# A change to a kernel

A Trainium2 kernel in raw Bass. Each change is traced through the code before it is run; then its result is given, and at the end why.

## The inputs

From the reference program:

~~~python
kernel_name = 'mk_recurrent_d2_jaxref_r8_d492d1'
~~~

The reference program's inputs, by name, type and shape:

~~~text
L0_attn_x: float32 [16, 256, 128]
L0_attn_A: float32 [64, 64]
L0_attn_Bw: float32 [64, 128]
L0_attn_Bb: float32 [64]
L0_attn_Cw: float32 [128, 64]
L0_attn_Cb: float32 [128]
L0_attn_Dw: float32 [128, 128]
L0_attn_Db: float32 [128]
L0_attn_W_ih: float32 [384, 128]
L0_attn_b_ih: float32 [384]
L0_attn_W_hh: float32 [384, 128]
L0_attn_b_hh: float32 [384]
L0_attn_proj_w: float32 [128, 128]
L0_attn_proj_b: float32 [128]
L0_attn_gate_w: float32 [2, 128]
L0_attn_gate_b: float32 [2]
L0_ffn_Wr: float32 [128, 8]
L0_ffn_W1: float32 [8, 128, 512]
L0_ffn_b1: float32 [8, 512]
L0_ffn_W2: float32 [8, 512, 128]
L0_ffn_b2: float32 [8, 128]
L1_attn_wq: float32 [1024, 128]
L1_attn_bq: float32 [1024]
L1_attn_wk: float32 [1024, 128]
L1_attn_bk: float32 [1024]
L1_attn_wv: float32 [1024, 128]
L1_attn_bv: float32 [1024]
L1_attn_wo: float32 [128, 1024]
L1_attn_bo: float32 [128]
L1_ffn_router_w: float32 [160, 128]
L1_ffn_expert_bias: float32 [160]
L1_ffn_w_gate: float32 [160, 64, 128]
L1_ffn_w_down: float32 [160, 128, 64]
L1_ffn_w_gate_shared: float32 [64, 128]
L1_ffn_w_down_shared: float32 [128, 64]
~~~

## The kernel

This version passes the check below. Parts that the changes do not touch are left out, as marked.

~~~python
from contextlib import ExitStack
import numpy as np
import concourse.bass as bass
from concourse import mybir
ALU = mybir.AluOpType
ACT = mybir.ActivationFunctionType
F32 = mybir.dt.float32
BF16 = mybir.dt.bfloat16
I32 = mybir.dt.int32
F32R = mybir.dt.float32r
U8 = mybir.dt.uint8
AX_X = mybir.AxisListType.X
P = 128
B, T = 16, 256
NTOK = B * T
NT = NTOK // P
NG = NTOK // 512
E0, F0 = 8, 512
FC = F0 // P
CAP0 = int(NTOK * 1.25 / E0)
# ... lines 21 to 28 left out
E1, TOPK1, F1 = 160, 8, 64
SLOT_TILES = -(-(NTOK * TOPK1 // P + E1 // 2) // 8) * 8
SLOTS = SLOT_TILES * P
NBODY = SLOT_TILES // 8
HB = B // 2
class Count:
    def __init__(self, sem):
        self.sem, self.n = sem, 0
# ... lines 37 to 40 left out
def build(nc, x, gin_w, half_w, misc_w, cols, rows, b2, w1, b1, w2,
          attn_w, attn_cols, attn_rows, router, router_row, w_gate, w_down, shared_gate, shared_down,
          jcols, sel_w, iotas, out):
    with ExitStack() as ctx:
        def sb(name, shape, dt=F32):
            return ctx.enter_context(nc.sbuf_tensor(name, shape, dt))
        def bank(name):
            return ctx.enter_context(nc.psum_tensor(name, [P, 512], F32))
        def sem(name):
            return ctx.enter_context(nc.semaphore(name))
        x_tok = sb("x_tok", [P, NT, P])
        xn_tok = sb("xn_tok", [P, NT, P])
        xnT = sb("xnT", [P, NTOK])
# ... lines 54 to 66 left out
        def sb(name, shape, dt=F32, stack=layer0):
            return stack.enter_context(nc.sbuf_tensor(name, shape, dt))
# ... lines 69 to 73 left out
        gin = sb("gin", [P, 4, B, T])
        hist_g = sb("hist_g", [P, B, T + 1])
        hist_s = sb("hist_s", [P, B, T + 1])
# ... lines 77 to 99 left out
        scr = hist_g[:, :, :].rearrange("p b t -> p (b t)")
        scr2 = hist_s[:, :, :].rearrange("p b t -> p (b t)")
        layer0.close()
        def sb(name, shape, dt=F32):
            return ctx.enter_context(nc.sbuf_tensor(name, shape, dt))
        def under(name, before, shape, dt):
            with ExitStack() as stack:
                if before:
                    stack.enter_context(nc.sbuf_tensor(name + "_before", [P, before], F32))
                return stack.enter_context(nc.sbuf_tensor(name, shape, dt))
        w_high1 = under("w_high1", NTOK, [P, 2 * HEADS * HD], F32R)
        gate1 = sb("gate1", [P, E1 * F1])
        down_stack = ExitStack()
        down1 = down_stack.enter_context(nc.sbuf_tensor("down1", [P, E1 // 2, P], F32))
        down_stack.close()
        comb = sb("comb", [P, NT, E1])
        place = sb("place", [P, NT, E1])
        w_high0 = under("w_high0", NTOK // 2, [P, 2 * HEADS * HD], F32R)
        att = sb("att", [P, NT, P])
        chosen = att[:, :, :].rearrange("p n d -> p (n d)")[:, 0:NT * E1 // 2].bitcast(BF16) \
            .rearrange("p (n e) -> p n e", e=E1)
# ... lines 121 to 126 stand in the diff
        arows = sb("arows", [P, HEADS * HD + P])
        sg_w = sb("sg_w", [P, F1])
        sd_w = sb("sd_w", [F1, P])
        place8 = sb("place8", [P, NT, TOPK1])
        slot = sb("slot", [P, NT, TOPK1], I32)
        w8 = sb("w8", [P, NT, TOPK1])
        top8 = sb("top8", [P, NT, TOPK1])
        pair_row = sb("pair_row", [1, 4 * P], U8)
        edge = sb("edge", [P, SLOT_TILES])
        iota = sb("iota", [P, P + E1 // 2])
        slot_iota, pair_iota = iota[:, 0:P], iota[:, P:P + E1 // 2]
        jcol = sb("jcol", [P, 4])
        tile_e = sb("tile_e", [P, 4])
        tile_edge = sb("tile_edge", [P, 4])
        tile_u8 = sb("tile_u8", [P, 4], U8)
        rows_g = sb("rows_g", [P, 16, P])
        small = rows_g[:, :, :].rearrange("p n d -> p (n d)")
        rT = small[:, 0:E1]
        cnt_f, cnt_inc, cnt_even, first_odd = (small[:, E1 + E1 // 2 * k:E1 + E1 // 2 * (k + 1)] for k in range(4))
        sel_f = small[:, E1:E1 + 63]
        cnt_i = small[:, 3 * E1:3 * E1 + E1 // 2].bitcast(I32)
# ... lines 148 to 154 left out
        def sb(name, shape, dt=F32, stack=attn_stack):
            return stack.enter_context(nc.sbuf_tensor(name, shape, dt))
# ... lines 157 to 169 left out
        def sb(name, shape, dt=F32):
            return ctx.enter_context(nc.sbuf_tensor(name, shape, dt))
# ... lines 172 to 179 left out
        ps_y = ctx.enter_context(nc.psum_tensor("ps_y", [P, 2, 512], F32))
        ps_t = [bank("ps_t0"), bank("ps_t1")]
        ps_r, ps_n, ps_zv, ps_rows = ps_rec[0], ps_rec[1], ps_t[0], ps_t[1]
        ps_qk, ps_v, ps_s, ps_ctx, ps_o = ps_rec[0], ps_rec[1], ps_up, ps_t[0], ps_t[1]
# ... lines 184 to 257 left out
        w_split = sem("w_split")
        xr_high = sem("xr_high")
        xr_ready = sem("xr_ready")
        qk_high = sem("qk_high")
        q_mm = sem("q_mm")
        qk_ready = sem("qk_ready")
        v_mm = sem("v_mm")
        v_ready = sem("v_ready")
        scores_done = sem("scores_done")
        max_ready = sem("max_ready")
        exp_done = sem("exp_done")
        tr_done = sem("tr_done")
        pt_copied = [sem("pt_copied0"), sem("pt_copied1")]
        pv_done = sem("pv_done")
        normed = sem("normed")
        ctxt_done = sem("ctxt_done")
        ctxT_ready = sem("ctxT_ready")
        out_done = sem("out_done")
        o_evicted = sem("o_evicted")
        weights_done = sem("weights_done")
        acc1_used = sem("acc1_used")
        own_ready = sem("own_ready")
# ... lines 280 to 286 stand in the diff
        x_in, x_turned, xT_ready, up1_done, silu1_done, h_turned, hT_ready, down1_done, y_out, y_stored = (
            [sem(f"{name}{h}") for h in range(2)] for name in
            ("x_in", "x_turned", "xT_ready", "up1_done", "silu1_done", "h_turned", "hT_ready",
             "down1_done", "y_out", "y_stored"))
        recip_done = sem("recip_done")
        xs_dram = nc.dram_tensor("xs_dram", (SLOTS, P), F32, kind="Internal").ap()
        ys_dram = nc.dram_tensor("ys_dram", (SLOTS, P), F32, kind="Internal").ap()
        xs0_dram = nc.dram_tensor("xs0_dram", (SLOTS0 + 2 * NTOK, P), F32, kind="Internal").ap()
        ys0_dram = nc.dram_tensor("ys0_dram", (SLOTS0 + P, P), F32, kind="Internal").ap()
        pair_dram = nc.dram_tensor("pair_dram", (4 * P,), U8, kind="Internal").ap()
        par_dram = nc.dram_tensor("par_dram", (4 * P,), F32, kind="Internal").ap()
        block = ctx.enter_context(nc.Block())
        @block.sync
        def _(sp):
            xd = x.rearrange("(n p) d -> p n d", p=P)
            for c in range(4):
                sp.dma_start(x_tok[:, 8 * c:8 * c + 8, :], xd[:, 8 * c:8 * c + 8, :]).then_inc(x_loaded[c], 16)
            sp.wait_ge(zeros_ready, 1)
            with sp.Fori(0, SLOTS0 // 1024) as i:
                sp.dma_start(xs0_dram[bass.ds(i * 1024, 1024), :].rearrange("(p r) d -> p (r d)", p=P), zeros[:, :]) \
                    .then_inc(zeroed0, 16)
            sp.dma_start(ys0_dram[SLOTS0:, :], zeros[:, 0:P]).then_inc(zeroed0, 16)
            with sp.Fori(0, SLOTS // 1024) as i:
                sp.dma_start(xs_dram[bass.ds(i * 1024, 1024), :].rearrange("(p r) d -> p (r d)", p=P), zeros[:, :]) \
                    .then_inc(zeroed, 16)
            def load_unit(g):
                sp.dma_start(slots0_x[:, :, :], xs0_dram[bass.ds(g * 256, 256), :].rearrange("(s p) d -> p s d", p=P)) \
# ... lines 314 to 317 left out
            sp.sem_inc(y0_stored, 16)
            with sp.Fori(0, UNITS0 * E0) as g:
# ... lines 320 to 322 left out
                sp.dma_start(ys0_dram[bass.ds(g * 256, 256), :].rearrange("(s p) d -> p s d", p=P),
                             slots0_y[:, :, :]).then_inc(y0_stored, 16)
            sp.wait_ge(x1_ready, NG)
            sp.wait_ge(x0_in, 16 * (UNITS0 * E0 + 1))
            for dst, src in ((rT, router), (rrow, router_row), (sg_w[:, :], shared_gate),
                             (sd_w[:, :], shared_down), (aw[:, :, :], attn_w.rearrange("p (k n) -> p k n", k=4)),
# ... lines 329 to 332 left out
            sp.dma_start(gate1[:, :], w_gate).then_inc(experts_loaded, 16)
# ... lines 334 to 339 left out
            sp.wait_ge(weights_done, 2 * 128)
            sp.dma_start(down1[:, :, :], w_down.rearrange("p (k n) -> p k n", n=P)).then_inc(experts_loaded, 16)
            def load_slots(it, h):
                sp.dma_start(slots_x[:, h, :].rearrange("p (s d) -> p s d", d=P),
                             xs_dram[bass.ds(it * 1024 + h * 512, 512), :].rearrange("(s p) d -> p s d", p=P)) \
                    .then_inc(x_in[h], 16)
            for k in range(2):
                sp.wait_ge(scattered[k], 16 * NT * TOPK1 // 2)
            sp.wait_ge(o_evicted, HB)
            for h in range(2):
                load_slots(0, h)
                sp.wait_ge(x_turned[h], 1)
                load_slots(1, h)
                sp.sem_inc(y_stored[h], 16)
            with sp.Fori(0, NBODY) as it:
                for h in range(2):
                    sp.wait_ge(x_turned[h], it + 2)
                    load_slots((it + 2) % NBODY, h)
                for h in range(2):
                    sp.wait_ge(y_out[h], it + 2)
                    sp.dma_start(ys_dram[bass.ds(it * 1024 + h * 512, 512), :].rearrange("(s p) d -> p s d", p=P),
# ... lines 361 to 367 stand in the diff
            for h in range(2):
                sp.wait_ge(x_in[h], 16 * (NBODY + 2))
                sp.wait_ge(y_stored[h], 16 * (NBODY + 1))
        @block.gpsimd
        def _(pool):
            nc.gpsimd.memset(zeros[:, :], 0.0).then_inc(zeros_ready, 1)
            def load_expert(e):
                pool.dma_start(w1_sb[:, e % 2, :], w1[e]).then_inc(w1_loaded[e % 2], 16)
                pool.dma_start(w2_sb[:, e % 2, :, :], w2[e].rearrange("(c p) d -> p c d", p=P)) \
                    .then_inc(w2_loaded[e % 2], 16)
            load_expert(0)
            load_expert(1)
            pool.wait_ge(slots0_ready, 1)
            pool.wait_ge(zeroed0, 16 * (SLOTS0 // 1024 + 1))
            pool.wait_ge(rnn_ready, STEPS_RESIDENT + 1)
            for n in range(NT):
                for k in range(2):
                    if n:
                        pool.wait_ge(scattered0[k], 16 * n)
                    nc.gpsimd.indirect_dma_start(xs0_dram, bass.IndirectOffsetOnAxis(ap=slot_to[:, n, k:k + 1], axis=0),
                                                 xn_tok[:, n, :], None).then_inc(scattered0[k], 16)
# ... lines 389 to 395 left out
            for n in range(NT):
                for k, dst in enumerate((xn_tok, second)):
                    if n:
                        pool.wait_ge(gathered0[k], 16 * n)
                    nc.gpsimd.indirect_dma_start(dst[:, n, :], None, ys0_dram,
                                                 bass.IndirectOffsetOnAxis(ap=slot_from[:, n, k:k + 1], axis=0)) \
# ... lines 402 to 404 left out
            for n in range(NT):
                for k in range(TOPK1):
                    if n or k >= 2:
                        pool.wait_ge(scattered[k % 2], 16 * (n * (TOPK1 // 2) + k // 2))
                    nc.gpsimd.indirect_dma_start(xs_dram, bass.IndirectOffsetOnAxis(ap=slot[:, n, k:k + 1], axis=0),
                                                 xn_tok[:, n, :], None).then_inc(scattered[k % 2], 16)
            for h in range(2):
                pool.wait_ge(y_stored[h], 16 * (NBODY + 1))
            for i in range(NT * TOPK1):
                if i >= 16:
                    pool.wait_ge(acc1_used, i - 15)
                if i >= 3:
                    pool.wait_ge(gathered[(i - 3) % 16], 16 * ((i - 3) // 16 + 1))
                nc.gpsimd.indirect_dma_start(rows_g[:, i % 16, :], None, ys_dram,
                                             bass.IndirectOffsetOnAxis(
# ... lines 420 to 422 left out
        def _(act):
# ... lines 424 to 430 left out
            def layer_norm(layer, scratch):
                for c in range(4):
                    act.wait_ge(centred, 4 * layer + c + 1)
                    nc.scalar.activation(scratch[:, 1024 * c:1024 * c + 1024],
                                         xn_tok[:, 8 * c:8 * c + 8, :].rearrange("p n d -> p (n d)"),
                                         ACT.Square).then_inc(squared, 1)
                act.wait_ge(var_ready, layer + 1)
                nc.scalar.activation(ln_std[:, :], ln_sq[:, :], ACT.Sqrt, bias=eps_col[:, :], scale=1.0 / P) \
                    .then_inc(std_ready, 1)
            layer_norm(0, scr2)
            for g in range(NG):
                act.wait_ge(turned, g + 1)
                nc.scalar.copy(xnT[:, 512 * g:512 * g + 512], ps_t[g % 2][:, :]).then_inc(xnT_ready, 1)
# ... lines 444 to 452 left out
            nc.scalar.activation(gate[:, :, :], gate[:, :, :], ACT.Tanh, scale=0.5).then_inc(exps_ready, 1)
            def step(t):
                act.wait_ge(r_done, t + 1)
                nc.scalar.activation(th_r[:, :], ps_r[:, 0:16], ACT.Tanh, scale=0.5).then_inc(thr_ready, 1)
                act.wait_ge(zv_done, t + 1)
                nc.scalar.activation(th_zv[:, :, :].rearrange("p k b -> p (k b)"), ps_zv[:, 0:32], ACT.Tanh,
                                     scale=0.5).then_inc(thzv_ready, 1)
                act.wait_ge(sumn_ready, t + 1)
                nc.scalar.activation(cand[:, :], sumn[:, :], ACT.Tanh, scale=0.5).then_inc(cand_ready, 1)
# ... lines 462 to 464 left out
            def unit(e, g):
                for j, chunks in enumerate(((0,), (1, 2), (3,), ())):
                    step(STEPS_BEFORE + g * 4 + j)
                    for c in chunks:
# ... lines 469 to 471 left out
                        nc.scalar.activation(h_sb[:, c % 2, :], ps_up[c % 2][:, 0:256], ACT.Gelu,
                                             bias=b1_sb[:, bass.ds(e * 4 + c, 1)]).then_inc(gelu_ready, 1)
# ... lines 474 to 490 left out
            for c in range(4):
                act.wait_ge(acc_final, c + 1)
                nc.scalar.activation(gin[:, 0, :, :].rearrange("p b t -> p (b t)")[:, 1024 * c:1024 * c + 1024],
                                     xn_tok[:, 8 * c:8 * c + 8, :].rearrange("p n d -> p (n d)"), ACT.Tanh, scale=0.5) \
                    .then_inc(silu_th, 1)
            layer_norm(1, att_flat)
            for g in range(NG):
                act.wait_ge(turned, NG + g + 1)
                nc.scalar.copy(xnT[:, 512 * g:512 * g + 512], ps_t[g % 2][:, :]).then_inc(xnT_ready, 1)
# ... lines 500 to 502 left out
            for n in range(NT):
                act.wait_ge(probs1_mm, n + 1)
                nc.scalar.activation(comb[:, n, :], ps_rec[n % 2][:, 0:E1], ACT.Sigmoid).then_inc(probs1_ready, 1)
            def copy_inputs(b, x):
                nc.scalar.activation(xb[:, :], xnT[:, bass.ds((b % B) * T, T)], ACT.Identity).then_inc(xb_ready, 1)
            def inputs_high(b, x):
                nc.scalar.activation(xr[:, 0, :], xnT[:, bass.ds((b % B) * T, T)], ACT.Identity).then_inc(xr_high, 1)
            def qk_out(p, j, x, waits):
                act.wait_ge(q_mm, p + 1 + x)
                if waits:
                    act.wait_ge(scores_done, p * 2 - 2)
                nc.scalar.activation(qT[:, j % 2, 0, :], ps_qk[:, 0:T], ACT.Identity, bias=acols[:, 0, j:j + 1])
                nc.scalar.activation(kT[:, j % 2, 0, :], ps_qk[:, T:2 * T], ACT.Identity, bias=acols[:, 1, j:j + 1]) \
                    .then_inc(qk_high, 1)
            def probs_out(h, waits):
                act.wait_ge(tr_done, h + 1)
                if waits:
                    act.wait_ge(pv_done, h - 1)
                nc.scalar.copy(probsT[:, 1, :, :].rearrange("p c t -> p (c t)"), ps_y[:, 1, :]) \
                    .then_inc(pt_copied[1], 1)
            def ctx_out(p, waits):
                act.wait_ge(ctxt_done, p + 1)
# ... lines 525 to 530 stand in the diff
                    for a in range(2):
                        h = p * 2 + a
                        act.wait_ge(max_ready, h + 1)
                        if not (first and j == 0):
                            act.wait_ge(tr_done, h - 1)
                        for i in range(2):
                            nc.scalar.activation(probs[:, a, i, :], ps_s[a][:, T * i:T * i + T], ACT.Exp,
                                                 bias=negmax[:, a, i:i + 1],
                                                 accum_out=sums[:, j % 4, i, a:a + 1]).then_inc(exp_done, 1)
                        if a == 0:
                            if not (first and j == 0):
                                probs_out(h - 1, not (first and j == 1))
                            if j == PAIRS - 1:
                                copy_inputs(b + 1, x)
                            if not (first and j < 2):
                                ctx_out(p - 2, not (first and j == 2))
# ... lines 547 to 552 stand in the diff
                        act.wait_ge(x_in[h], 16 * (NBODY + 2))
                        act.wait_ge(y_stored[h], 16 * (NBODY + 1))
                inputs_high(b0, x)
                if x:
                    act.wait_ge(q_mm, b0 * PAIRS + 1 + x)
                    nc.scalar.copy(xb[:, :], xnT[:, T * b0:T * b0 + T]).then_inc(xb_ready, 1)
                else:
                    copy_inputs(0, 0)
                qk_out(b0 * PAIRS, 0, x, False)
                attend(b0, x, True)
                with act.Fori(b0 + 1, b0 + HB) as b:
                    attend(b, x, False)
                probs_out((b0 + HB) * HEADS - 1, True)
                for p in (b0 * PAIRS + HB * PAIRS - 2, b0 * PAIRS + HB * PAIRS - 1):
                    ctx_out(p, True)
            attend_half(0, 0)
            for h in range(2):
                act.sem_inc(silu1_done[h], 1)
            act.sem_inc(y_out[0], 1)
            def xT_out(it, h):
                act.wait_ge(x_turned[h], it + 1)
                nc.scalar.copy(slots_xT[:, h, :], ps_rec[h][:, :]).then_inc(xT_ready[h], 1)
            def silu(it, h):
                act.wait_ge(up1_done[h], it + 1)
                act.wait_ge(h_turned[h], it + 1)
                nc.scalar.activation(hid[:, h, :], ps_up[h][:, :], ACT.Silu).then_inc(silu1_done[h], 1)
            for h in range(2):
                xT_out(0, h)
            nc.scalar.activation(ln_std[:, 0:1], ln_std[:, 0:1], ACT.Silu)
            with act.Fori(0, NBODY) as it:
                for h in range(2):
                    silu(it, h)
                for h in range(2):
                    xT_out(it + 1, h)
                act.wait_ge(down1_done[0], it + 1)
                act.wait_ge(y_stored[0], 16 * (it + 1))
                nc.scalar.copy(slots_y[:, 0, :], ps_t[0][:, :]).then_inc(y_out[0], 1)
            for g in range(NG):
                act.wait_ge(shared_mm, g + 1)
# ... lines 592 to 601 stand in the diff
            def turn(g, layer=0):
                pe.wait_ge(xn_ready, 4 * layer + g // 2 + 1)
                if g >= 2:
                    pe.wait_ge(xnT_ready, NG * layer + g - 1)
                for s in range(4):
                    last = nc.tensor.transpose(ps_t[g % 2][:, 128 * s:128 * s + 128], xn_tok[:, 4 * g + s, :], ident)
                last.then_inc(turned, 1)
            turn(0)
            for g in range(NG):
                if g + 1 < NG:
                    turn(g + 1)
                pe.wait_ge(xnT_ready, g + 1)
                for k, dst in enumerate((ps_up[0][:, :], ps_up[1][:, :], ps_y[:, 0, :], ps_y[:, 1, :])):
                    if g:
                        pe.wait_ge(gin_act if k < 2 else gin_dve, 2 * (g - 1) + k % 2 + 1)
                    nc.tensor.matmul(dst, ginw[:, 128 * k:128 * k + 128], xnT[:, 512 * g:512 * g + 512],
                                     start=True, stop=True).then_inc(gin_mm, 1)
                for s in range(4):
                    n = 4 * g + s
                    nc.tensor.matmul(ps_rec[0][:, 10 * n:10 * n + 10], xnT[:, 128 * n:128 * n + 128], rgT,
                                     start=True, stop=False)
# ... lines 623 to 629 left out
            def keep_warm(n):
                for _ in range(n):
                    nc.tensor.matmul(ps_y[:, 1, :], warm_b[:, 0:P], warm_b[:, 0:512], start=True, stop=True)
# ... lines 633 to 673 left out
            def down(g, ep, wbuf, j):
# ... lines 675 to 678 left out
                for s in range(2):
                    last = nc.tensor.matmul(ps_y[:, 0, P * s:P * s + P], h_sb[:, j % 2, P * s:P * s + P],
# ... lines 681 to 693 left out
            pe.wait_ge(gin_act, 2 * NG)
            pe.wait_ge(gin_dve, 2 * NG)
# ... lines 696 to 715 left out
            for n in range(NT):
# ... lines 717 to 723 left out
                nc.tensor.matmul(ps_t[n % 2][:, 0:128], hist_g[:, b, 1 + 128 * h:129 + 128 * h], projT,
                                 start=True, stop=False)
                nc.tensor.matmul(ps_t[n % 2][:, 0:128], ones[0:1, :], rows_sb[0:1, 256:384],
                                 start=False, stop=True).then_inc(y_ready, 1)
            for g in range(NG):
# ... lines 729 to 731 left out
            for n in range(NT):
                pe.wait_ge(xnT_ready, NG + n // 4 + 1)
# ... lines 734 to 761 left out
            def qk_mm(b, j, p, x):
# ... lines 763 to 766 left out
                for k in range(2):
                    cols_k = slice(HEADS * HD * k + P * j, HEADS * HD * k + P * j + P)
# ... lines 769 to 783 left out
            def both_scores(j):
                for i in range(2):
                    for k, (a_, b_) in enumerate(((0, 0), (0, 1), (1, 0))):
                        for a in range(2):
                            rows_a = slice(HD * a, HD * a + HD)
# ... lines 789 to 793 left out
            def turn_probs(h, p, a, waits):
# ... lines 795 to 797 left out
                for kc in range(2):
                    for i in range(2):
                        last = nc.tensor.transpose(ps_y[:, a, T * kc + P * i:T * kc + P * i + P],
# ... lines 801 to 820 left out
            def project(p, j, b_out):
                pe.wait_ge(ctxT_ready, p + 1)
                if j == 0 and b_out is not None:
                    pe.wait_ge(o_evicted, b_out)
# ... lines 825 to 829 left out
            def attend(b, x, first):
                for j in range(PAIRS):
                    p = b * PAIRS + j
                    early = first and j == 0
# ... lines 834 to 837 left out
                    for a in range(2):
                        h = p * 2 + a
                        if not (early and a == 0):
                            turn_probs(h - 1, p - 1 + a, 1 - a, not (first and 2 * j + a - 1 < 2))
                        if not early:
                            values(h - 2, p - 1, (j - 1) % PAIRS, a, x, not (first and j == 1))
                        if a == 0:
                            if not (first and j < 2):
                                turn_ctx(p - 2, p + 1 + x)
                            qk_mm(b + (j + 1) // PAIRS, (j + 1) % PAIRS, p + 1, x)
                        else:
                            v_mm_(b + (j + 1) // PAIRS, (j + 1) % PAIRS, p + 1, x, not (first and j < 2))
                            if not (first and j < 2):
                                jo = (j - 2) % PAIRS
                                project(p - 2, jo, None if first else b)
            def attend_half(b0, x):
# ... lines 854 to 857 left out
                with pe.Fori(b0 + 1, b0 + HB) as b:
                    attend(b, x, False)
                p = (b0 + HB) * PAIRS
# ... lines 861 to 869 left out
            pe.wait_ge(o_evicted, HB)
            pe.wait_ge(v_ready, HB * PAIRS + 1)
            pe.wait_ge(qk_ready, HB * PAIRS + 1)
            for h in range(2):
                pe.sem_inc(h_turned[h], 1)
# ... lines 875 to 882 left out
            def turn_hidden(it, h):
                pe.wait_ge(silu1_done[h], it + 2)
                for s in range(4):
                    last = nc.tensor.transpose(ps_y[:, h, P * s:P * s + P], hid[:, h, P * s:P * s + P], ident)
                last.then_inc(h_turned[h], 1)
            next_word = [pe.alloc_register(f"next_word{h}") for h in range(2)]
            def load_word(it, h):
                pe.reg_load(next_word[h], words[0:1, bass.ds(it * 2 + h, 1)])
# ... lines 891 to 894 left out
            with pe.Fori(0, NBODY) as it:
# ... lines 896 to 898 left out
                    pairs.append([nc.s_assert_within((word // 256 ** s) % 128, 0, E1 // 2 - 1,
                                                     skip_runtime_bounds_check_because="the table holds pairs")
                                  for s in range(4)])
                for h in range(2):
                    pe.wait_ge(xT_ready[h], it + 1)
                    pe.wait_ge(silu1_done[h], it + 1)
                    for s in range(4):
                        last = nc.tensor.matmul(ps_up[h][:, P * s:P * s + P], slots_xT[:, h, P * s:P * s + P],
                                                gate1[:, bass.ds(pairs[h][s] * P, P)], start=True, stop=True)
                    last.then_inc(up1_done[h], 1)
                turn_hidden(it, 0)
                load_word(it + 1, 0)
                turn_slots(it + 1, 0)
                turn_hidden(it, 1)
                load_word(it + 1, 1)
                turn_slots(it + 1, 1)
                for h in range(2):
                    pe.wait_ge(hT_ready[h], it + 1)
                    pe.wait_ge(y_out[h], it + 1)
                    for s in range(4):
                        last = nc.tensor.matmul(ps_t[h][:, P * s:P * s + P], hidT[:, h, P * s:P * s + P],
# ... lines 920 to 946 stand in the diff
            def chain(ins):
                dve.wait_ge(dve_done, steps.raised_by(ins))
            def across(col, shape):
                return col.unsqueeze(len(shape) - 1).to_broadcast(shape)
            V = nc.vector
            chain(V.memset(eps_col[:, :], EPS))
            def layer_norm(layer, scratch):
                for c in range(4):
                    s = slice(8 * c, 8 * c + 8)
                    if layer == 0:
                        dve.wait_ge(x_loaded[c], 16)
                    chain(V.tensor_reduce(ln_sum[:, s], x_tok[:, s, :], AX_X, ALU.add))
                    chain(V.tensor_scalar(ln_mean[:, s], ln_sum[:, s], 1.0 / P, None, ALU.mult))
                    V.tensor_tensor(xn_tok[:, s, :], x_tok[:, s, :], across(ln_mean[:, s], [P, 8, P]), ALU.subtract) \
                        .then_inc(centred, 1)
                for c in range(4):
                    s = slice(8 * c, 8 * c + 8)
                    dve.wait_ge(squared, 4 * layer + c + 1)
                    red = V.tensor_reduce(ln_sq[:, s],
                                          scratch[:, 1024 * c:1024 * c + 1024].rearrange("p (n d) -> p n d", d=P),
                                          AX_X, ALU.add)
# ... lines 968 to 970 left out
                for c in range(4):
                    s = slice(8 * c, 8 * c + 8)
                    V.tensor_tensor(xn_tok[:, s, :], xn_tok[:, s, :], across(ln_rstd[:, s], [P, 8, P]), ALU.mult) \
# ... lines 974 to 982 left out
            for g in range(NG):
                dve.wait_ge(gin_mm, 4 * g + 3)
                V.tensor_scalar(gin[:, 2, 2 * g:2 * g + 2, :], ps_y[:, 0, :].rearrange("p (b t) -> p b t", b=2),
                                gin_bias[:, 2:3], None, ALU.add).then_inc(gin_dve, 1)
                dve.wait_ge(gin_mm, 4 * g + 4)
                V.tensor_scalar(gin[:, 3, 2 * g:2 * g + 2, :], ps_y[:, 1, :].rearrange("p (b t) -> p b t", b=2),
# ... lines 989 to 1048 left out
            dve.sem_inc(y0_out, 1)
# ... lines 1050 to 1070 left out
            def unit(e, g):
# ... lines 1072 to 1075 left out
                V.tensor_tensor(slots0_y[:, :, :], ps_y[:, 0, 0:256].rearrange("p (s d) -> p s d", d=P),
                                b2_sb[:, bass.ds(e * P, P)].unsqueeze(1).to_broadcast([P, 2, P]), ALU.add) \
# ... lines 1078 to 1088 left out
            for n in range(NT):
                dve.wait_ge(y_scaled, n + 1)
                V.scalar_tensor_tensor(out=gin[:, 2, n // 2, 128 * (n % 2):128 * (n % 2) + 128],
                                       in0=ps_t[n % 2][:, 0:128], scalar=gate[:, n, 1:2],
                                       in1=gin[:, 1, n // 2, 128 * (n % 2):128 * (n % 2) + 128],
                                       op0=ALU.mult, op1=ALU.add).then_inc(y_used, 1)
                if n >= NT // 2:
# ... lines 1096 to 1098 left out
                    for m in (2 * n - NT, 2 * n - NT + 1):
                        V.tensor_scalar(xn_tok[:, m, :], xn_tok[:, m, :], w0[:, m, 0:1], None, ALU.mult) \
                            .then_inc(first_scaled, 1)
                    for m in (2 * n - NT, 2 * n - NT + 1):
                        dve.wait_ge(first_scaled, m + 1)
                        last = V.scalar_tensor_tensor(out=xn_tok[:, m, :], in0=second[:, m, :], scalar=w0[:, m, 1:2],
                                                      in1=xn_tok[:, m, :], op0=ALU.mult, op1=ALU.add)
# ... lines 1106 to 1108 left out
            moe = xn_tok[:, :, :].rearrange("p n d -> p (n d)")
            s_all = gin[:, 2, :, :].rearrange("p b t -> p (b t)")
            x_all = x_tok[:, :, :].rearrange("p n d -> p (n d)")
            quarters = [slice(1024 * c, 1024 * c + 1024) for c in range(4)]
# ... lines 1113 to 1119 left out
            dve.wait_ge(x1_ready, NG)
# ... lines 1121 to 1186 left out
                last = V.tensor_reduce(tile_e[:, c:c + 1], junk[:, c % 2, 0:E1 // 2], AX_X, ALU.add)
            chain(last)
            chain(V.tensor_scalar(tile_e[:, :], tile_e[:, :], float(E1 // 2 - 1), None, ALU.min))
            V.tensor_copy(tile_u8[:, :], tile_e[:, :]).then_inc(table_ready, 1)
            for c in range(4):
                last = V.scalar_tensor_tensor(out=junk[:, c % 2, 0:E1 // 2], in0=pair_iota, scalar=tile_e[:, c:c + 1],
                                              in1=first_odd, op0=ALU.is_equal, op1=ALU.mult,
                                              accum_out=tile_edge[:, c:c + 1])
                chain(last)
            V.scalar_tensor_tensor(out=tile_edge[:, :], in0=jcol[:, :], scalar=-float(P), in1=tile_edge[:, :],
                                   op0=ALU.mult, op1=ALU.add).then_inc(table_ready, 1)
            chain(V.tensor_reduce(ln_sum[:, :], top8[:, :, :], AX_X, ALU.add))
            chain(V.tensor_scalar(ln_sum[:, :], ln_sum[:, :], 1e-9, None, ALU.add))
            chain(V.reciprocal(ln_mean[:, :], ln_sum[:, :]))
            def weights_of(n, k):
                if not (isinstance(n, int) and n == 0 and k < 2):
                    dve.wait_ge(weights_done, n * TOPK1 + k - 1)
                V.scalar_tensor_tensor(out=junk[:, k % 2, :], in0=place[:, n, :], scalar=place8[:, n, k:k + 1],
                                       in1=comb[:, n, :], op0=ALU.is_equal, op1=ALU.mult,
                                       accum_out=w8[:, n, k:k + 1]).then_inc(weights_done, 1)
            def add_row(m, t4, k):
# ... lines 1208 to 1219 stand in the diff
                    .then_inc(xr_ready, 1)
            def qk_low(p, j, x):
                dve.wait_ge(qk_high, p + 1 + x)
                for k, dst in enumerate((qT, kT)):
                    last = V.scalar_tensor_tensor(out=dst[:, j % 2, 1, :], in0=ps_qk[:, T * k:T * k + T],
                                                  scalar=acols[:, k, j:j + 1], in1=dst[:, j % 2, 0, :].bitcast(F32),
                                                  op0=ALU.add, op1=ALU.subtract)
                last.then_inc(qk_ready, 1)
            def values_out(p, j, x, waits):
                dve.wait_ge(v_mm, p + 1 + x)
                if waits:
                    dve.wait_ge(pv_done, p * 2 - 2)
                V.tensor_tensor(v_sb[:, j % 2, :, :], ps_v[:, 0:2 * P].rearrange("p (i d) -> p i d", i=2),
                                arows[:, P * j:P * j + P].unsqueeze(1).to_broadcast([P, 2, P]), ALU.add) \
                    .then_inc(v_ready, 1)
            def probs_out(h, waits):
                dve.wait_ge(tr_done, h + 1)
                if waits:
                    dve.wait_ge(pv_done, h - 1)
                V.tensor_copy(probsT[:, 0, :, :].rearrange("p c t -> p (c t)"), ps_y[:, 0, :]).then_inc(pt_copied[0], 1)
            def normalise(p, j, waits):
# ... lines 1241 to 1249 left out
            def output_out(b):
                dve.wait_ge(out_done, b * PAIRS + PAIRS)
                V.tensor_tensor(att[:, bass.ds(b * 2, 2), :], ps_o[:, 0:2 * P].rearrange("p (i d) -> p i d", i=2),
                                arows[:, HEADS * HD:].unsqueeze(1).to_broadcast([P, 2, P]), ALU.add) \
                    .then_inc(o_evicted, 1)
            def attend(b, x, first):
                for j in range(PAIRS):
                    p = b * PAIRS + j
                    for a in range(2):
                        dve.wait_ge(scores_done, p * 2 + a + 1)
                        V.tensor_reduce(negmax[:, a, :], ps_s[a][:, :].rearrange("p (i t) -> p i t", i=2), AX_X,
                                        ALU.max, negate=True).then_inc(max_ready, 1)
                    for k in range(4):
                        if x == 0:
                            weights_of(b * 4 + j // 2, j % 2 * 4 + k)
                        else:
                            add_row(b - HB, j // 2, j % 2 * 4 + k)
                    probs_out(p * 2, not (first and j == 0))
                    qk_low(p + 1, (j + 1) % PAIRS, x)
                    if j == PAIRS - 2:
                        inputs_low(b + 1, x)
# ... lines 1271 to 1276 stand in the diff
                inputs_low(b0, x)
                qk_low(b0 * PAIRS, 0, x)
                values_out(b0 * PAIRS, 0, x, False)
                attend(b0, x, True)
                with dve.Fori(b0 + 1, b0 + HB) as b:
                    attend(b, x, False)
                p = (b0 + HB) * PAIRS
                normalise(p - 1, (p - 1) % PAIRS, True)
                output_out(b0 + HB - 1)
            attend_half(0, 0)
            dve.wait_ge(weights_done, NT * TOPK1)
            chain(V.tensor_tensor(w8[:, :, :], w8[:, :, :], across(ln_mean[:, :], [P, NT, TOPK1]), ALU.mult))
            chain(V.tensor_scalar(w8[:, :, :], w8[:, :, :], 2.5, None, ALU.mult))
            dve.wait_ge(table_loaded, 32)
            chain(V.tensor_copy(edge[0:F1, :], par_row[0:F1, 0:SLOT_TILES]))
            chain(V.tensor_scalar(edge[F1:P, :], par_row[F1:P, 0:SLOT_TILES], -1.0, 0.5, ALU.mult, ALU.add))
            dve.sem_inc(y_out[1], 1)
            with dve.Fori(0, NBODY) as it:
                for h in range(2):
                    V.tensor_tensor(own[:, h, :].rearrange("p (s n) -> p s n", n=P),
                                    slot_iota.unsqueeze(1).to_broadcast([P, 4, P]),
                                    edge[:, bass.ds(it * 8 + h * 4, 4)].unsqueeze(2).to_broadcast([P, 4, P]),
                                    ALU.is_lt).then_inc(own_ready, 1)
                for h in range(2):
                    dve.wait_ge(h_turned[h], it + 2)
                    dve.wait_ge(own_ready, it * 2 + h + 1)
                    V.tensor_tensor(hidT[:, h, :], ps_y[:, h, :], own[:, h, :], ALU.mult).then_inc(hT_ready[h], 1)
                dve.wait_ge(down1_done[1], it + 1)
                dve.wait_ge(y_stored[1], 16 * (it + 1))
# ... lines 1306 to 1323 stand in the diff
    I = {k: np.asarray(v) for k, v in inputs.items()}
    f = np.float32
    def padT(w):
        m = np.zeros((P, P), w.dtype)
        m[:w.shape[1], :w.shape[0]] = w.T
        return m
    wih, whh = I["L0_attn_W_ih"], I["L0_attn_W_hh"]
    gin_w = np.concatenate([wih[0:128].T, wih[128:256].T, padT(I["L0_attn_Bw"]), wih[256:384].T], 1)
    cw = padT(I["L0_attn_Cw"])
    cw[64], cw[65] = I["L0_attn_Cb"], I["L0_attn_Db"]
    half_w = np.concatenate([whh[0:128].T, whh[128:256].T, whh[256:384].T, padT(I["L0_attn_A"]),
                             cw, I["L0_attn_proj_w"].T], 1)
    desc = np.tile(np.arange(8, 0, -1, dtype=f)[None], (P, 1))
    slot_base = np.tile(np.array([e * 2 * CAP0 + k * CAP0 - 1 for k in range(2) for e in range(E0)], f)[None], (P, 1))
    spare = np.array([[SLOTS0 + k * NTOK + n * P + p for n in range(NT) for k in range(2)] for p in range(P)], f)
    misc = np.concatenate([np.eye(P, dtype=f), np.triu(np.ones((P, P), f)), np.ones((P, P), f),
                           I["L0_attn_Dw"].T, desc, I["L0_ffn_Wr"], I["L0_attn_gate_w"].T, slot_base, spare], 1)
    bb = np.zeros((P, 1), f)
    bb[:64, 0] = I["L0_attn_Bb"]
    cols = np.concatenate([I["L0_attn_b_ih"].reshape(3, P).T, I["L0_attn_b_hh"].reshape(3, P).T, bb,
                           np.zeros((P, 1), f)], 1)
    rows = np.concatenate([I["L0_attn_Cb"], I["L0_attn_Db"], I["L0_attn_proj_b"], np.zeros(8, f),
                           I["L0_attn_gate_b"]])[None]
    arrays = {
        "x": I["L0_attn_x"].reshape(NTOK, P), "gin_w": gin_w, "half_w": half_w, "misc_w": misc, "cols": cols,
# ... lines 1349 to 1356 left out
        "w_down": I["L1_ffn_w_down"].reshape(E1 // 2, 2, P, F1).transpose(1, 3, 0, 2).reshape(P, -1),
        "shared_gate": I["L1_ffn_w_gate_shared"].T, "shared_down": I["L1_ffn_w_down_shared"].T,
        "jcols": np.arange(4 * P, dtype=f).reshape(P, 4), "sel_w": np.tile(np.eye(63, dtype=f)[31], (P, 1)),
        "iotas": np.concatenate([np.arange(P, dtype=f)[None] * np.where(np.arange(P) < F1, 1, -1).astype(f)[:, None],
# ... lines 1361 to 1366 left out
    out = nc.dram_tensor("out", (NTOK, P), F32, kind="ExternalOutput").ap()
    build(nc, out=out, **aps)
    r = _run(nc, [arrays], core_ids=[0])
    return r.results[0]["out"].reshape(B, T, P)
~~~

## The check

Each version is built for the chip and then run in the instruction-level simulator with its race detector on. The run must end, and the outputs must be finite and agree with the reference within bounds. A version can fail by a data race, a semaphore race, a deadlock, NaN or inf, wrong values, a read of memory that it has not written, or a refusal by the build. The simulator fills memory that was never written with NaN and refuses most reads of bytes that still belong to an earlier tile.

## Change 1, to the kernel above

~~~diff
--- before.py
+++ after.py
@@ -121,6 +121,7 @@
         att_flat = att[:, :, :].rearrange("p n d -> p (n d)")
         w_qk_high = [w_high0[:, :], w_high1[:, :]]
         hsT = gate1[:, 0:NTOK]
+        th_y = gate1[:, NTOK:NTOK + 512]
         w_low = under("w_low", 0, [P, 2 * HEADS * HD], F32R)
         aw = sb("aw", [P, 4, HEADS * HD])
         acols = sb("acols", [P, 2, PAIRS])
@@ -280,7 +281,8 @@
         shared_mm = sem("shared_mm")
         shared_ready = sem("shared_ready")
         shared_y = sem("shared_y")
-        y1_ready = sem("y1_ready")
+        y1_filled = sem("y1_filled")
+        y1_part = sem("y1_part")
         y1_silu = sem("y1_silu")
         y1_done = sem("y1_done")
         gathered = [sem(f"gathered{i}") for i in range(16)]
@@ -361,7 +363,7 @@
                                  slots_y[:, h, :].rearrange("p (s d) -> p s d", d=P)).then_inc(y_stored[h], 16)
             outd = out.rearrange("(n p) d -> p n d", p=P)
             for g in range(NG):
-                sp.wait_ge(y1_done, g + 1)
+                sp.wait_ge(y1_done, g + 2)
                 sp.dma_start(outd[:, 4 * g:4 * g + 4, :], x_tok[:, 4 * g:4 * g + 4, :]).then_inc(stored, 16)
             sp.wait_ge(stored, 16 * NG)
             sp.wait_ge(zeroed, 16 * (SLOTS // 1024))
@@ -525,6 +527,11 @@
                 if waits:
                     act.wait_ge(out_done, p)
                 nc.scalar.copy(ctxT[:, :], ps_v[:, T:2 * T]).then_inc(ctxT_ready, 1)
+            def gate_y1(m):
+                act.wait_ge(acc1_used, m * 32)
+                act.wait_ge(y1_done, m)
+                nc.scalar.activation(th_y.rearrange("p (n d) -> p n d", d=P), xn_tok[:, bass.ds(m * 4 - 4, 4), :],
+                                     ACT.Tanh, scale=0.5).then_inc(y1_silu, 1)
             def attend(b, x, first):
                 for j in range(PAIRS):
                     p = b * PAIRS + j
@@ -547,6 +554,8 @@
                             qk_out(p + 1, (j + 1) % PAIRS, x, not (first and j == 0))
                         elif j == PAIRS - 2:
                             inputs_high(b + 1, x)
+                        elif j == 2 and x and not first:
+                            gate_y1(b - HB)
             def attend_half(b0, x):
                 if x:
                     for h in range(2):
@@ -592,10 +601,7 @@
                 nc.scalar.activation(hsT[0:F1, 512 * g:512 * g + 512], ps_y[0:F1, g % 2, :], ACT.Silu) \
                     .then_inc(shared_ready, 1)
             attend_half(HB, 1)
-            for g in range(NG):
-                act.wait_ge(y1_ready, g + 1)
-                nc.scalar.activation(xn_tok[:, 4 * g:4 * g + 4, :], xn_tok[:, 4 * g:4 * g + 4, :], ACT.Silu) \
-                    .then_inc(y1_silu, 1)
+            gate_y1(NG)
         @block.tensor
         def _(pe):
             pe.wait_ge(consts_loaded, 16 * 7)
@@ -920,27 +926,33 @@
                                                 down1[:, :, :].rearrange("p k n -> p (k n)")[
                                                     :, bass.ds(pairs[h][s] * P, P)], start=True, stop=True)
                     last.then_inc(down1_done[h], 1)
+            def shared_down_mm(g):
+                pe.wait_ge(shared_ready, g + 1)
+                if g >= 2:
+                    pe.wait_ge(y1_filled, g - 1)
+                for s in range(4):
+                    n = 4 * g + s
+                    last = nc.tensor.matmul(ps_t[g % 2][:, P * s:P * s + P], hsT[0:F1, P * n:P * n + P], sd_w[:, :],
+                                            start=True, stop=True)
+                last.then_inc(shared_y, 1)
+            for h in range(2):
+                pe.wait_ge(y_out[h], NBODY + 1)
             for g in range(NG):
                 if g >= 2:
                     pe.wait_ge(shared_ready, g - 1)
                 nc.tensor.matmul(ps_y[0:F1, g % 2, :], sg_w[:, :], xnT[:, 512 * g:512 * g + 512],
                                  start=True, stop=True).then_inc(shared_mm, 1)
+                if g:
+                    shared_down_mm(g - 1)
+            shared_down_mm(NG - 1)
             pe.wait_ge(shared_ready, NG)
             for h in range(2):
                 pe.wait_ge(y_stored[h], 16 * (NBODY + 1))
                 pe.wait_ge(xT_ready[h], NBODY + 1)
                 pe.wait_ge(y_out[h], NBODY + 1)
                 pe.wait_ge(x_in[h], 16 * (NBODY + 2))
+            pe.wait_ge(y1_filled, NG)
             attend_half(HB, 1)
-            pe.wait_ge(o_evicted, B)
-            for g in range(NG):
-                if g >= 2:
-                    pe.wait_ge(y1_ready, g - 1)
-                for s in range(4):
-                    n = 4 * g + s
-                    last = nc.tensor.matmul(ps_y[:, g % 2, P * s:P * s + P], hsT[0:F1, P * n:P * n + P], sd_w[:, :],
-                                            start=True, stop=True)
-                last.then_inc(shared_y, 1)
         @block.vector
         def _(dve):
             steps = Count(dve_done)
@@ -1208,12 +1220,24 @@
                 n = m * 4 + t4
                 dve.wait_ge(gathered[(t4 % 2) * 8 + k], 16 * (m * 2 + t4 // 2 + 1))
                 row = rows_g[:, (t4 % 2) * 8 + k, :]
+                if k:
+                    dve.wait_ge(acc1_used, m * 32 + t4 * 8 + k)
+                V.scalar_tensor_tensor(out=xn_tok[:, n, :], in0=row, scalar=w8[:, n, k:k + 1],
+                                       in1=xn_tok[:, n, :], op0=ALU.mult, op1=ALU.add).then_inc(acc1_used, 1)
+            def output_part(m, k):
+                q = bass.ds(m * 4 - 4, 4)
+                th = th_y.rearrange("p (n d) -> p n d", d=P)
                 if k == 0:
-                    V.tensor_scalar(xn_tok[:, n, :], row, w8[:, n, 0:1], None, ALU.mult).then_inc(acc1_used, 1)
+                    dve.wait_ge(y1_silu, m)
+                    V.scalar_tensor_tensor(out=th, in0=th, scalar=1.0, in1=xn_tok[:, q, :],
+                                           op0=ALU.add, op1=ALU.mult).then_inc(y1_part, 1)
+                elif k == 1:
+                    dve.wait_ge(y1_part, m * 2 - 1)
+                    V.tensor_tensor(th, th, att[:, q, :], ALU.mult).then_inc(y1_part, 1)
                 else:
-                    dve.wait_ge(acc1_used, m * 32 + t4 * 8 + k)
-                    V.scalar_tensor_tensor(out=xn_tok[:, n, :], in0=row, scalar=w8[:, n, k:k + 1],
-                                           in1=xn_tok[:, n, :], op0=ALU.mult, op1=ALU.add).then_inc(acc1_used, 1)
+                    dve.wait_ge(y1_part, m * 2)
+                    V.scalar_tensor_tensor(out=x_tok[:, q, :], in0=th, scalar=0.5, in1=x_tok[:, q, :],
+                                           op0=ALU.mult, op1=ALU.add).then_inc(y1_done, 1)
             def inputs_low(b, x):
                 dve.wait_ge(xr_high, b + 1 + x)
                 V.tensor_tensor(xr[:, 1, :], xnT[:, bass.ds((b % B) * T, T)], xr[:, 0, :].bitcast(F32), ALU.subtract) \
@@ -1271,6 +1295,8 @@
                     values_out(p + 1, (j + 1) % PAIRS, x, not (first and j == 0))
                     if j == 1 and not first:
                         output_out(b - 1)
+                    if x and not first and 3 <= j <= 5:
+                        output_part(b - HB, j - 3)
                     if not (first and j == 0):
                         normalise(p - 1, (j - 1) % PAIRS, not (first and j == 1))
             def attend_half(b0, x):
@@ -1306,18 +1332,16 @@
                 V.tensor_copy(slots_y[:, 1, :], ps_t[1][:, :]).then_inc(y_out[1], 1)
             V.tensor_copy(w_qk_high[1], w_qk_high[0]).then_inc(w_split, 1)
             dve.wait_ge(w_split, 2)
+            for g in range(NG):
+                dve.wait_ge(shared_y, g + 1)
+                V.tensor_copy(xn_tok[:, 4 * g:4 * g + 4, :], ps_t[g % 2][:, :].rearrange("p (n d) -> p n d", d=P)) \
+                    .then_inc(y1_filled, 1)
+            dve.wait_ge(y1_filled, NG)
+            dve.sem_inc(y1_done, 1)
             attend_half(HB, 1)
-            for g in range(NG):
-                q = slice(4 * g, 4 * g + 4)
-                dve.wait_ge(shared_y, g + 1)
-                dve.wait_ge(acc1_used, 32 * g + 32)
-                V.tensor_tensor(xn_tok[:, q, :], xn_tok[:, q, :],
-                                ps_y[:, g % 2, :].rearrange("p (n d) -> p n d", d=P), ALU.add).then_inc(y1_ready, 1)
-            for g in range(NG):
-                q = slice(4 * g, 4 * g + 4)
-                dve.wait_ge(y1_silu, g + 1)
-                chain(V.tensor_tensor(xn_tok[:, q, :], xn_tok[:, q, :], att[:, q, :], ALU.mult))
-                V.tensor_tensor(x_tok[:, q, :], x_tok[:, q, :], xn_tok[:, q, :], ALU.add).then_inc(y1_done, 1)
+            dve.wait_ge(o_evicted, B)
+            for k in range(3):
+                output_part(NG, k)
 def kernel(**inputs):
     import concourse.bacc as _bacc
     from concourse.bass_utils import run_bass_kernel_spmd as _run
~~~

### Trace

1. The hunks in order:
 - `th_y = gate1[:, NTOK:NTOK + 512]` is a new view, columns 4096 to 4607 of gate1.
 - `y1_ready` becomes `y1_filled` and `y1_part`.
 - The SP stores of x_tok wait for `y1_done` g + 2.
 - ACT gains `gate_y1(m)`, called at j == 2, a == 1 of the second half's later trips and once at the end. Its old Silu loop goes.
 - PE does the shared down products before attention into ps_t[0/1], not after it into ps_y, and waits for `y1_filled`.
 - DVE `add_row` accumulates onto xn_tok from k = 0. `output_part` is new, called at j = 3, 4, 5.
 - The DVE tail copies ps_t into xn_tok, raises `y1_done` once, and ends with `output_part(NG, k)`.

2. Counts for `gate_y1`. Trip b = 8 + m follows 32·m add_row increments: m = 1 after trip b = 8 gives 32, and m = 7 gives 224. `y1_done` starts at 1, so m = 1 passes. Part 2 of m = 1 raises it to 2, and m = 2 passes. The final m = 8 needs 1 + 7 = 8 and 256 rows, all issued by DVE before it waits for `y1_silu` 8. No cycle appears.

3. `output_part` at m = 1: part 0 waits for `y1_silu` 1, which ACT posts at j = 2, and raises `y1_part` to 1. Part 1 waits for 1 and raises it to 2, and part 2 waits for 2. At m = 8 the values are 15 and 16. SP with g = 0 needs 2, met by m = 1. With g = 7 it needs 9 = 1 + 8. The counts agree.

4. Is att complete when part 1 reads it at j = 4? Output b - 1 is evicted at j = 1. At j = 2 PE's `project` for jo = 0 waits for `o_evicted` b, and DVE's wait for pair j = 4's `scores_done` lies behind that PE instruction. The last group is covered by `dve.wait_ge(o_evicted, B)`. This closes, which matters because the Trainium skill's VectorE page says engine order alone does not secure a read after write.

5. Bank hand-over in the shared path. PE first waits for both `y_out` counts at NBODY + 1, so the expert results have left ps_t. `shared_down_mm(2)` waits for `y1_filled` 1 before reusing ps_t[0], and `shared_down_mm(7)` waits for 6. `pe.wait_ge(y1_filled, NG)` precedes attention, where ps_ctx is ps_t[0] and ps_o is ps_t[1]. Each matmul has start=True and stop=True, writes its own 128 columns, and has no later accumulation for a cleared bit to spoil. This closes.

6. The first add_row reads xn_tok as an input. `dve.wait_ge(y1_filled, NG)` stands before `attend_half(HB, 1)`, so all 32 tiles are written. Scatters that read the old xn_tok ended before expert slot loading began, by SP's waits for `scattered`. The algebra is ((tanh(y/2) + 1)·y·att)·0.5 = silu(y)·att, then added to x_tok. Operands are SBUF fp32 on ACT and DVE, and [P, 4, 128] matches the 512 columns of th_y.

7. Who else owns gate1 columns 4096 to 4607? `w_high1 = under("w_high1", NTOK, [P, 2 * HEADS * HD], F32R)` reserves 4096 fp32 columns before w_high1, then closes its stack. `gate1 = sb("gate1", [P, E1 * F1])` is next and takes the same base with 10240 columns. So w_high1 begins at gate1 column 4096. add_row uses tile index j // 2 inside groups of four, so PAIRS is 8. With P = 128 columns per pair, HEADS·HD is 1024 and w_high1 spans gate1 columns 4096 to 6143. th_y is exactly w_high1 columns 0 to 511.

8. Is w_high1 dead by then? `w_qk_high = [w_high0[:, :], w_high1[:, :]]`, and DVE runs `V.tensor_copy(w_qk_high[1], w_qk_high[0])` just before the second half. The reason for a second copy shows in the layout: w_high0 lies 2048 columns into att, under tiles 16 to 31, which the second half overwrites. The indexing line inside `qk_mm` is left out, but its `cols_k = slice(HEADS * HD * k + P * j, ...)` and x argument fit this array. The weights must therefore live through b = 8 to 15. For k = 0, pairs 0 to 3 use columns 0 to 511, the very bytes of th_y.

9. Follow the trips. In b = 8 no gate runs and the weights are intact. In b = 9, ACT's gate at j = 2, a = 1 writes tanh values over the high part of four pairs' Q weights. DVE then replaces them with (th + 1)·y and the product with att. In b = 10, pairs 0 to 3 multiply xnT by these leftovers instead of the high part. The same holds through b = 15. Nothing restores w_high1.

10. Does this appear first as an unordered access? The last Q read of columns 384 to 511 in b = 9 is pair 3, issued by PE at j = 2. ACT's a == 0 branch at j = 2 calls `qk_out(p + 1, ...)`, which waits for that pair's `q_mm`, before the a == 1 branch reaches the gate. Pairs 4 to 7 read Q columns from 512 up, and K columns start at 1024.

11. The next overlapping read is pair 0 of b = 10, issued by PE at j = 7. By then DVE has passed parts 0, 1 and 2 at j = 3 to 5 under `y1_silu` and `y1_part`, and it posts `qk_ready` for later pairs that PE's scores need. The gate's write precedes DVE's part 0. The overwrites are thus ordered on both sides: no race, but a lost operand.

12. Would the values be non-finite? Both th and the product are finite fp32 numbers. The scores are reduced to a maximum, and that maximum is subtracted before the Exp, so the softmax stays finite. Its probabilities are wrong for eight of sixteen heads in batches 10 to 15.

13. Forecast: the semaphore counts and bank hand-overs hold, so the run should end. The certain fault is th_y lying on the live high Q weights, which no wait can mend. Finite outputs that disagree with the reference for the last six batches are expected. A race report on the aliased bytes is a lesser possibility, since part of the PE wait code is left out.

Verdict before the run: it gives wrong values (chance of passing: 5 in 100).

### Result

The version read memory that it had not written, or went out of bounds.

~~~text
RuntimeError: Attempt to read data for sbuf tensor w_high1 (id: 48) accessed memory that's potentially conflicting with
  - gate1 (line 104, 
~~~

## Trying a fix

Step 7 names the overlap and step 9 the read that meets it. The message's `w_high1` (id 48) is the tensor read; `gate1`, line 104, owns the conflicting bytes. The 512 columns written through `th_y` must not overlap `w_high1`; here they move beyond its last column, 6143.

~~~diff
--- before.py
+++ after.py
@@ -122,5 +122,5 @@
         w_qk_high = [w_high0[:, :], w_high1[:, :]]
         hsT = gate1[:, 0:NTOK]
-        th_y = gate1[:, NTOK:NTOK + 512]
+        th_y = gate1[:, NTOK + 2 * HEADS * HD:NTOK + 2 * HEADS * HD + 512]
         w_low = under("w_low", 0, [P, 2 * HEADS * HD], F32R)
         aw = sb("aw", [P, 4, HEADS * HD])
~~~

The view becomes gate1 columns 6144 to 6655, above hsT and w_high1 and inside its 10240 columns, so no space is added. The expert matmuls that read gate1 precede the shared products, which `y1_filled` and `y1_done` order before the first gate. No count changes. The remaining risks are a left-out alias of those columns, or a later fault in the new tail that the stop at w_high1 hid; both look small. Chance of passing: 87 in 100.

The patched version passed the check.

The run passes, so `th_y` at `NTOK + 2 * HEADS * HD` clears the refusal. It cures the fault: the gating values leave the live weights, with no wait added and no part of the change given up. Any 512 columns from 6656 to 10239 look equally usable. The run does not isolate the left-out uses of `gate1`, and the patched version was not run on a chip.

## Why change 1 failed

The deciding rule is in the check: most reads of bytes that still belong to another tensor are refused, and this read was one of them. Before the change, `V.tensor_copy(w_qk_high[1], w_qk_high[0])` rewrote the high weights after the expert loop, and the later hsT writes stopped at column 4095, so nothing took those bytes back under another name. A chip (not run) would be harmed by the failing version: by the code, later Q products take gating values as weights.

The trace in hindsight. Steps 7 to 9 reached the cause, and their arithmetic holds. The false step is 13, whose forecast that the run should end with finite wrong outputs did not hold. The order argued in steps 10 and 11 is not contradicted by the message, but those steps left a question out. Step 10 asked only "Does this appear first as an unordered access?", and step 11 closed with "no race, but a lost operand". Neither asked which tensor owned the bytes at the read, though the write and the read go through two separate `nc.sbuf_tensor` allocations. The refusal comes at an overlapping read, before any output can be compared, so step 13's finite wrong outputs describe a chip run (not run), not this check. The semaphore counts in steps 2, 3 and 5 recount correctly, and the patched version passes with them unchanged.

To carry over. When a scratch view is moved into a tensor that shares addresses with another, compute its columns in both and find the other's last read. If live bytes are overwritten under a different tensor name, expect this simulator to refuse the read before any values are compared.
